# A change to a kernel

A Trainium2 kernel in raw Bass. Each change is traced through the code before it is run; then its result is given, and at the end why.

## The inputs

From the reference program:

~~~python
kernel_name = 'mk_macaron_d1_jaxref_r8_0dc3fc'
~~~

The reference program's inputs, by name, type and shape:

~~~text
L0_attn_hidden_states: float32 [16, 256, 128]
L0_attn_Wq: float32 [128, 128]
L0_attn_Wk: float32 [128, 128]
L0_attn_Wv: float32 [128, 128]
L0_attn_Wo: float32 [128, 128]
L0_ffn_gate_w: float32 [8, 128]
L0_ffn_expert_bias: float32 [8]
L0_ffn_w1: float32 [8, 128, 352]
L0_ffn_w2: float32 [8, 352, 128]
L0_ffn_w3: float32 [8, 128, 352]
~~~

## The kernel

This version passes the check below. Parts that the changes do not touch are left out, as marked.

~~~python
from contextlib import ExitStack
import concourse.bass as bass
import numpy as np
from concourse import mybir
P = 128
BATCH, SEQ, D = 16, 256, 128
HEADS, HD = 16, 8
PAIRS = HEADS // 2
EXPERTS, HIDDEN, TOP_K = 8, 352, 2
TILES = BATCH * SEQ // P
HALVES = 2
TH = TILES // HALVES
NB = BATCH // HALVES
NT = TOP_K * TH + EXPERTS - 1
NP = TOP_K * TH // 2
NS = EXPERTS - 1
NL = NP + NS
HC = -(-HIDDEN // P)
HT = HIDDEN - (HC - 1) * P
WROW = 2 * HIDDEN + HC * D
# ... lines 21 to 24 left out
RG = TH // 4
RING = 4
XR = 12
KT = TOP_K * TH
NTERM = 7
STACK = HD * NTERM
ROWS = 64
F32, BF16, I32 = mybir.dt.float32, mybir.dt.bfloat16, mybir.dt.int32
ALU, ACT, AX = mybir.AluOpType, mybir.ActivationFunctionType, mybir.AxisListType
C_ID, C_BEFORE, C_ONES = 0, P, 2 * P
# ... lines 35 to 56 left out
def wait(eng, sem, value):
    if value > 0:
        eng.wait_ge(sem, value)
def aside(sides, i):
    for side, ticks, settle in sides:
        advance(side, ticks, i)
        if i == settle:
            for _ in side:
                pass
# ... lines 66 to 72 stand in the diff
        def sem(name):
            return ctx.enter_context(nc.semaphore(name))
        X = sb("X", [P, TILES, D])
        CT = sb("CT", [P, C_END])
        WR = sb("WR", [P, WRING, WROW])
        GATE = sb("GATE", [P, EXPERTS])
        BIAS = sb("BIAS", [P, EXPERTS])
        ident = CT[:, C_ID:C_ID + P]
        ones = CT[:, C_ONES:C_ONES + P]
        stats6 = sb("stats6", [P, TH, 6])
        mean, var, rstd, rough = ([sb(f"{n}{h}", [P, TH]) for h in range(HALVES)]
                                  for n in ("mean", "var", "rstd", "rough"))
        amean, arstd = sb("amean", [P, TILES]), sb("arstd", [P, TILES])
# ... lines 86 to 92 stand in the diff
        biased, found = sb("biased", te3), sb("found", te3)
        chosen = sb("chosen", [P, TOP_K, TH, EXPERTS])
        picked = sb("picked", [P, TOP_K, TH, EXPERTS])
        colmax, total = sb("colmax", [P, TH]), sb("total", [P, TH])
        coef = sb("coef", [P, TOP_K, TH])
        et3 = [P, EXPERTS, TH]
# ... lines 99 to 109 left out
        rows = sb("rows", [P, TOP_K, TH, D])
        pos, tile_of = sb("pos", [P, KT], I32), sb("tile_of", [P, KT], I32)
        posb, tileb = sb("posb", [P, KT], BF16), sb("tileb", [P, KT], BF16)
        partb, rest = sb("partb", [P, 3, KT], BF16), sb("rest", [P, KT])
# ... lines 114 to 125 left out
        normed_rows = [nc.dram_tensor(f"normed_rows{h}", [TH * P, D], F32).ap() for h in range(HALVES)]
# ... lines 127 to 142 left out
        scratch = nc.dram_tensor("stacks", [2, 2, 2, PAIRS, HD, NTERM, SEQ], BF16).ap()
        banks = ctx.enter_context(nc.psum_tensor("banks", [P, 8, 512], F32))
        PS = [banks[:, b, :] for b in range(8)]
        s_x = [sem(f"s_x{h}") for h in range(HALVES)]
        s_const = sem("s_const")
        s_wl = [sem(f"s_wl{r}") for r in range(WRING)]
        s_half = sem("s_half")
# ... lines 150 to 155 stand in the diff
        s_xn = [sem(f"s_xn{h}") for h in range(HALVES)]
        s_hot, s_inv, s_idx, s_brow, s_scores = (sem(n) for n in ("s_hot", "s_inv", "s_idx", "s_brow", "s_scores"))
        s_xe = [sem(f"s_xe{r}") for r in range(XR)]
        s_scaled = sem("s_scaled")
        s_xt, s_xte, s_u1, s_tail, s_u3 = sem("s_xt"), sem("s_xte"), sem("s_u1"), sem("s_tail"), sem("s_u3")
        s_act, s_acttail, s_hid, s_hidtail = sem("s_act"), sem("s_acttail"), sem("s_hid"), sem("s_hidtail")
        s_y, s_ye = sem("s_y"), sem("s_ye")
        s_st = [sem(f"s_st{r}") for r in range(RING)]
        GC = 4
        s_gath = [[sem(f"s_gath{h}_{c}") for c in range(GC)] for h in range(HALVES)]
        s_comb = sem("s_comb")
        s_out = sem("s_out")
        s_xa, s_at, s_ate, s_qk, s_v, s_ve = (sem(n) for n in ("s_xa", "s_at", "s_ate", "s_qk", "s_v", "s_ve"))
        s_hi, s_res, s_mid, s_lo = (sem(n) for n in ("s_hi", "s_res", "s_mid", "s_lo"))
        s_wr = [sem(f"s_wr{q}") for q in range(2)]
        s_stack = [[sem(f"s_stack{q}_{c}") for c in range(2)] for q in range(3)]
        s_mrow = [sem(f"s_mrow{q}") for q in range(3)]
        s_s, s_max, s_nm, s_nmt, s_nmte = (sem(n) for n in ("s_s", "s_max", "s_nm", "s_nmt", "s_nmte"))
        s_sc, s_exp2, s_av, s_ove = (sem(n) for n in ("s_sc", "s_exp2", "s_av", "s_ove"))
        s_ot, s_on, s_ont, s_onte, s_proj, s_add = (sem(n) for n in ("s_ot", "s_on", "s_ont", "s_onte",
                                                                     "s_proj", "s_add"))
        s_wa, s_vzero = sem("s_wa"), sem("s_vzero")
        chain = [0]
        def link(eng, ins):
            chain[0] += 1
            ins.then_inc(s_dve, 1)
            eng.wait_ge(s_dve, chain[0])
# ... lines 183 to 190 left out
        def norm_sums(eng, h, mean):
            eng.wait_ge(s_dve, chain[0])
            link(eng, eng.tensor_tensor(msum[:], stats6[:, :, 1], stats6[:, :, 4], ALU.add))
            link(eng, eng.tensor_tensor(mdiff[:], stats6[:, :, 1], stats6[:, :, 4], ALU.subtract))
            link(eng, eng.tensor_tensor(var[h][:], stats6[:, :, 2], stats6[:, :, 5], ALU.add))
            yield
            link(eng, eng.tensor_scalar(mean, msum[:], 0.5, None, ALU.mult))
            link(eng, eng.scalar_tensor_tensor(msq[:], mdiff[:], 0.25, mdiff[:], ALU.mult, ALU.mult))
# ... lines 199 to 210 stand in the diff
                combine_part(eng, g, h, c)
                yield
                for i in range(c * TH // GC, (c + 1) * TH // GC):
                    eng.wait_ge(s_comb, GC * g + c + 1)
                    chain[0] += 1
                    eng.bn_stats(stats6[:, i, :], X[:, h * TH + i, :]).then_inc(s_dve, 1)
                yield
            tiles = slice(h * TH, (h + 1) * TH)
            yield from norm_sums(eng, h, amean[:, tiles])
# ... lines 220 to 259 stand in the diff
            yield
            link(eng, eng.tensor_tensor(score[:], weight[:], over_e(total[:, :]), ALU.mult))
            link(eng, eng.tensor_tensor(biased[:], score[:], over_t(BIAS[:, :]), ALU.add))
            yield
            for k in range(TOP_K):
                link(eng, eng.tensor_reduce(colmax[:], biased[:], AX.X, ALU.max))
# ... lines 266 to 277 left out
            eng.tensor_reduce(rowsum[:], taken[:], AX.X, ALU.add).then_inc(s_rowsum, 1)
            yield
            for k in range(TOP_K):
                link(eng, eng.tensor_tensor(picked[:, k], chosen[:, k], score[:], ALU.mult))
            yield
            link(eng, eng.tensor_reduce(coef[:], picked[:], AX.X, ALU.add))
            yield
            flat = lambda a: a[:].rearrange("p e t -> p (e t)")
            link(eng, eng.tensor_tensor_scan(flat(upto), CT[:, C_SEG:C_PART], flat(taken), 0.0,
# ... lines 287 to 292 stand in the diff
            link(eng, eng.tensor_tensor(over[:], counts.unsqueeze(2).to_broadcast(et),
                                        CT[:, C_STEP:C_TILE].unsqueeze(1).to_broadcast(et), ALU.is_gt))
            link(eng, eng.tensor_reduce(tiles_of[:], over[:], AX.X, ALU.add))
            link(eng, eng.tensor_reduce(pairs_of[:], over[:, :, 1:TH:2], AX.X, ALU.add))
            ones_e = CT[:, C_ONES:C_ONES + EXPERTS]
            link(eng, eng.tensor_tensor_scan(last_pair[:], ones_e, pairs_of[:], 0.0, ALU.mult, ALU.add))
# ... lines 299 to 308 left out
            link(eng, eng.tensor_scalar(wrapped[:], beyond[:], float(NS), -(NS + 2.0), ALU.is_ge, ALU.mult))
            link(eng, eng.tensor_tensor(beyond[:], beyond[:], wrapped[:], ALU.add))
            link(eng, eng.tensor_scalar(beyond[:], beyond[:], float(P), float(2 * NP * P), ALU.mult, ALU.add))
            link(eng, eng.scalar_tensor_tensor(beyond[:], last_pair[:], -2.0 * P, beyond[:], ALU.mult, ALU.add))
            yield
# ... lines 314 to 320 stand in the diff
            link(eng, eng.tensor_tensor(over[:], over[:], over_te(beyond), ALU.mult))
            yield
            link(eng, eng.tensor_tensor(place[:], place[:], over_te(start), ALU.add))
            link(eng, eng.tensor_tensor(place[:], place[:], over[:], ALU.add))
# ... lines 325 to 342 left out
            eng.tensor_tensor(brow[:, 0], there[:], CT[:, C_TOK:C_IOTA].unsqueeze(2).to_broadcast([P, KT, NT]),
                              ALU.mult).then_inc(s_hot, 1)
            eng.tensor_scalar(brow[:, 1], there[:], CT[:, C_PART:C_PART + 1], None, ALU.mult).then_inc(s_hot, 1)
            yield
            for c in range(4):
                part = slice(c * KT // 4, (c + 1) * KT // 4)
                shape = [P, KT // 4, P]
                eng.tensor_tensor(hot[:, part, :], iota[:].unsqueeze(1).to_broadcast(shape),
                                  posb[:, part].unsqueeze(2).to_broadcast(shape), ALU.is_equal).then_inc(s_hot, 1)
                yield
            for first, last, end in ((0, NP, last_pair), (NP, NL, last_single)):
                ne = [P, last - first, EXPERTS]
                link(eng, eng.tensor_tensor(passed[:, first:last, :],
                                            CT[:, C_TILE + first:C_TILE + last].unsqueeze(2).to_broadcast(ne),
                                            end[:, :].unsqueeze(1).to_broadcast(ne), ALU.is_ge))
            yield
# ... lines 359 to 416 stand in the diff
                    last = eng.matmul(PS[7][:, 0:2 * NT], hot[:, i, :], brow[:, 0:2, i, :],
                                      start=i == 0, stop=i == KT - 1)
# ... lines 419 to 425 stand in the diff
                for i in range(c * KT // 4, (c + 1) * KT // 4):
                    last = eng.matmul(PS[7][:, 128:128 + 3 * NT], hot[:, i, :], brow[:, 2:5, i, :],
                                      start=i == 0, stop=i == KT - 1)
                if c == 3:
# ... lines 430 to 446 stand in the diff
        def root_gpsimd(eng, n):
            eng.wait_ge(s_var, n + 1)
            eng.tensor_tensor(rough[n % 2][:], var[n % 2][:], half_power[:], ALU.pow).then_inc(s_pow, 1)
        def load_of(i):
            g, j = i // NL, i % NL
# ... lines 452 to 454 left out
            return g, l, 2, 2 * l * P
        def tiles_until(i):
# ... lines 457 to 468 stand in the diff
                eng.indirect_dma_start(xe[:, i % XR, a, :], None, normed_rows[h],
                                       bass.IndirectOffsetOnAxis(ap=idx[h][:, tile:tile + 1], axis=0))\
                   .then_inc(s_xe[i % XR], 16)
# ... lines 472 to 477 stand in the diff
                wait(eng, s_comb, GC * (g - 1) + n * GC // KT + 1)
            eng.indirect_dma_start(rows[:, k, t, :], None, slots_out[h],
                                   bass.IndirectOffsetOnAxis(ap=slot[h][:, k, t:t + 1], axis=0))\
               .then_inc(s_gath[h][t * GC // TH], 16)
        def combine_part(eng, g, h, c):
            per = TH // GC
            eng.wait_ge(s_gath[h][c], 16 * TOP_K * per * (g // HALVES + 1))
# ... lines 485 to 487 left out
            eng.scalar_tensor_tensor(xc, a, 0.5, xc, ALU.mult, ALU.add).then_inc(s_comb, 1)
# ... lines 489 to 492 left out
        def expert_sync(eng, first, last):
            lag = 2
            def weights(i):
# ... lines 496 to 499 left out
                wait(eng, s_y, i - WRING + 1)
# ... lines 501 to 512 left out
        def expert_tensor(eng, first, last, *sides):
            def turn(i):
                g, l, w, row = load_of(i)
                eng.wait_ge(s_scaled, tiles_until(i))
                wait(eng, s_xte, i)
                for a in range(w):
                    done = eng.transpose(PS[0][:, a * P:(a + 1) * P], xe[:, i % XR, a, :], ident)
                done.then_inc(s_xt, 1)
            def up(i):
# ... lines 522 to 525 left out
                wait(eng, s_act, i - 1)
                for c in range(HC - 1):
                    done = eng.matmul(PS[2 + 2 * (i % 2)][:, c * n:(c + 1) * n], WR[:, r, c * P:(c + 1) * P], x,
                                      start=True, stop=True)
                done.then_inc(s_u1, 1)
                wait(eng, s_hidtail, i)
                for k in range(2):
                    done = eng.matmul(PS[6][0:HT, k * n:(k + 1) * n],
                                      WR[:, r, (k + 1) * HIDDEN - HT:(k + 1) * HIDDEN], x, start=True, stop=True)
                done.then_inc(s_tail, 1)
                wait(eng, s_hid, i - 1)
                for c in range(HC - 1):
                    done = eng.matmul(PS[3 + 2 * (i % 2)][:, c * n:(c + 1) * n],
                                      WR[:, r, HIDDEN + c * P:HIDDEN + (c + 1) * P], x, start=True, stop=True)
                done.then_inc(s_u3, 1)
            def down(i):
# ... lines 542 to 544 left out
                wait(eng, s_ye, i)
                for a in range(w):
                    for c in range(HC):
                        k = P if c < HC - 1 else HT
                        done = eng.matmul(PS[1][:, a * D:(a + 1) * D],
# ... lines 550 to 552 left out
                done.then_inc(s_y, 1)
# ... lines 554 to 562 left out
        def expert_scalar(eng, first, last, *sides):
            def turned(i):
                g, l, w, row = load_of(i)
                eng.wait_ge(s_xt, i + 1)
                wait(eng, s_u3, i - 1)
                eng.copy(xeT[:, i % 2, 0:w * P], PS[0][:, 0:w * P]).then_inc(s_xte, 1)
            turned(first)
            for i in range(first, last + 1):
                if i < last:
                    g, l, w, row = load_of(i)
                    n = w * P
                    eng.wait_ge(s_u1, i + 1)
                    wait(eng, s_hid, i - 1)
                    eng.activation(act1[:, i % 2, 0:2 * n], PS[2 + 2 * (i % 2)][:, 0:2 * n], ACT.Silu).then_inc(s_act, 1)
                    eng.wait_ge(s_tail, i + 1)
                    eng.activation(act1[0:HT, i % 2, 2 * n:3 * n], PS[6][0:HT, 0:n], ACT.Silu).then_inc(s_acttail, 1)
                if i + 1 < last:
                    turned(i + 1)
                if i > first:
                    g, l, w, row = load_of(i - 1)
                    r = (i - 1) % RING
                    eng.wait_ge(s_y, i)
                    wait(eng, s_st[r], 16 * ((i - 1) // RING))
                    eng.copy(ye[:, r, 0:w, :].rearrange("p a d -> p (a d)"), PS[1][:, 0:w * D]).then_inc(s_ye, 1)
                aside(sides, i)
        def expert_vector(eng, first, last, *sides):
            def scaled(i):
                g, l, w, row = load_of(i)
                eng.wait_ge(s_xe[i % XR], landed(i))
                for a in range(w):
                    x, tile = xe[:, i % XR, a, :], row // P + a
                    eng.tensor_scalar(x, x, sc[g % HALVES][:, tile:tile + 1], None, ALU.mult).then_inc(s_scaled, 1)
            scaled(first)
            scaled(first + 1)
            for i in range(first, last):
# ... lines 598 to 602 left out
                wait(eng, s_y, i - 1)
                eng.tensor_tensor(hidT[0:HT, i % 2, 2 * n:3 * n], PS[6][0:HT, n:2 * n], act1[0:HT, i % 2, 2 * n:3 * n],
                                  ALU.mult).then_inc(s_hidtail, 1)
                eng.wait_ge(s_u3, i + 1)
                eng.wait_ge(s_act, i + 1)
                eng.tensor_tensor(hidT[:, i % 2, 0:2 * n], PS[3 + 2 * (i % 2)][:, 0:2 * n], act1[:, i % 2, 0:2 * n],
                                  ALU.mult).then_inc(s_hid, 1)
# ... lines 610 to 614 left out
        def attention_tensor(eng, side, ticks):
            for n in range(-3, BATCH + 1):
                ahead, nxt, now, done = (0 <= n + 3 < BATCH, 0 <= n + 1 < BATCH, 0 <= n < BATCH, 0 <= n - 1 < BATCH)
                for u in range(PAIRS):
                    if now and u == 0:
                        eng.wait_ge(s_mrow[n % 3], 32 * (n // 3 + 1))
                    for k in range(2):
                        largest = largest_scores(eng, maxima_of(n, u), k)
                        scores = head_scores(eng, n, u, k) if now else iter(())
                        for _ in range(2):
                            next(largest, None)
                            next(scores, None)
                    if u % 2 == 0 and u > 0 and now:
# ... lines 628 to 633 stand in the diff
                        wait(eng, s_ve, m)
                        wait(eng, s_nmte, n + 1)
                        wait(eng, s_add, n - 1)
# ... lines 637 to 648 stand in the diff
                            last = eng.matmul(PS[6][:, kt * P:(kt + 1) * P], xaT[:, kt * P:(kt + 1) * P], WV[:],
                                              start=True, stop=True)
                        last.then_inc(s_v, 1)
                    if nxt and u == 3:
                        eng.wait_ge(s_nm, n + 2)
                        eng.wait_ge(s_ve, min(n + 4, BATCH))
                        wait(eng, s_add, n - 1)
# ... lines 656 to 659 left out
                    if done and u in (4, 5):
                        qt = u - 4
                        eng.wait_ge(s_ove, 2 * n)
                        if u == 4:
                            eng.wait_ge(s_ve, min(n + 4, BATCH))
                            eng.wait_ge(s_nmte, min(n + 2, BATCH))
                            wait(eng, s_add, n - 1)
# ... lines 667 to 671 left out
                    if done and u == 6:
                        eng.wait_ge(s_on, 2 * n)
                        for qt in range(2):
                            last = eng.transpose(PS[6][:, qt * P:(qt + 1) * P], on[:, qt, :], ident)
                        last.then_inc(s_ont, 1)
                    if done and u == 7:
                        eng.wait_ge(s_onte, n)
                        for qt in range(2):
                            last = eng.matmul(PS[6][:, qt * P:(qt + 1) * P], onT[:, qt * P:(qt + 1) * P], WO[:],
# ... lines 681 to 686 stand in the diff
            m, pair = todo
            q, f = m % 3, 2 * (PAIRS * m + pair) + e
            if pair % 4 == 0 and e == 0:
                eng.wait_ge(s_stack[q][pair // 4], 64 * (m // 3 + 1))
            wait(eng, s_max, f - 1)
            rows = slice(ROWS * e, ROWS * e + STACK)
# ... lines 693 to 697 left out
        def head_scores(eng, n, u, k):
            e, q, f = 1 - k, n % 3, 2 * (PAIRS * n + u) + k
            wait(eng, s_exp2, f - 2)
            rows = slice(ROWS * e, ROWS * e + STACK + 2)
# ... lines 702 to 706 left out
        def values(eng, n, g):
            eng.wait_ge(s_exp2, 2 * (PAIRS * n + 2 * g + 2))
            if g == 0:
                eng.wait_ge(s_ve, n + 1)
            if g % 2 == 0:
                wait(eng, s_ove, 2 * n + g // 2)
# ... lines 713 to 719 left out
        def attention_scalar(eng, side, ticks):
            for n in range(-3, BATCH + 1):
                ahead, nxt, now, done = (0 <= n + 3 < BATCH, 0 <= n + 1 < BATCH, 0 <= n < BATCH, 0 <= n - 1 < BATCH)
                for u in range(PAIRS):
                    if now:
                        wait(eng, s_av, PAIRS // 2 * n + u // 2 - 1)
# ... lines 726 to 730 left out
                    if u == 1 and done:
                        read_values(eng, n - 1, 1)
                    if u == 5 and now:
                        read_values(eng, n, 0)
                    if u == 0 and ahead:
# ... lines 736 to 741 stand in the diff
                            eng.wait_ge(s_wr[n % 2], 64 * ((n + 2) // 2 + 1))
                        eng.copy(split[:, :, 0, :], PS[6][:, :].rearrange("p (s n) -> p s n", s=2)).then_inc(s_hi, 1)
                    if u == 2 and ahead:
                        eng.wait_ge(s_res, n + 4)
                        eng.copy(split[:, :, 1, :], resid[:, :, :]).then_inc(s_mid, 1)
                        q = (n + 3) % 4
                        eng.wait_ge(s_v, n + 4)
# ... lines 749 to 754 stand in the diff
                            eng.wait_ge(s_mrow[n % 3], 32 * (n // 3 + 1))
                        eng.copy(nmT[:], PS[6][0:4 * PAIRS, :].bitcast(BF16)[:, 0:SEQ]).then_inc(s_nmte, 1)
                    if u == 6 and done:
                        eng.wait_ge(s_ont, n)
# ... lines 759 to 764 stand in the diff
            eng.copy(oT[:, 2 * i:2 * i + 2, :].rearrange("p c n -> p (c n)"), PS[5][:, :]).then_inc(s_ove, 1)
        def normed_pair(eng, n):
            wait(eng, s_at, n)
            for i in range(2):
                t = 2 * n + i
                eng.tensor_scalar(xa[:, i, :], X[:, t, :], amean[:, t:t + 1], arstd[:, t:t + 1],
                                  ALU.subtract, ALU.mult).then_inc(s_xa, 1)
        def attention_vector(eng, side, ticks):
            normed_pair(eng, 0)
            for n in range(-3, BATCH + 1):
                ahead, nxt, now, done = (0 <= n + 3 < BATCH, 0 <= n + 1 < BATCH, 0 <= n < BATCH, 0 <= n - 1 < BATCH)
                for u in range(PAIRS):
                    if u == 2 and ahead:
                        eng.wait_ge(s_hi, n + 4)
                        eng.tensor_tensor(resid[:], PS[6][:, :].rearrange("p (s n) -> p s n", s=2),
                                          split[:, :, 0, :], ALU.subtract).then_inc(s_res, 1)
                    todo = maxima_of(n, u)
                    if todo is not None:
                        m, pair = todo
                        for e in range(2):
                            f = 2 * (PAIRS * m + pair) + e
                            eng.wait_ge(s_s, f + 1)
                            if pair == 0 and e == 0:
                                wait(eng, s_nm, m)
                            eng.tensor_reduce(mx[:, :, e, pair], PS[3 + e][:, :].rearrange("p (q n) -> p q n", q=2),
                                              AX.X, ALU.max).then_inc(s_max, 1)
                    if u == 2 and ahead:
                        eng.wait_ge(s_mid, n + 4)
                        eng.tensor_tensor(split[:, :, 2, :], resid[:], split[:, :, 1, :], ALU.subtract).then_inc(s_lo, 1)
                    if u == 2 and nxt:
                        eng.wait_ge(s_max, 2 * PAIRS * (n + 2))
                        wait(eng, s_nmt, n + 1)
# ... lines 797 to 799 left out
                        eng.scalar_tensor_tensor(n4[:, :, 1, :], m4, -1.0, n4[:, :, 0, :], ALU.mult,
                                                 ALU.subtract).then_inc(s_nm, 1)
                    if u in (4, 5) and done:
# ... lines 803 to 806 left out
                        wait(eng, s_ont, n - 1)
                        eng.tensor_tensor(on[:, qt, :].rearrange("p (a d) -> p a d", d=HD), sums[:, :, 0:HD],
                                          rsum[:, qt, :].unsqueeze(2).to_broadcast([P, HEADS, HD]),
                                          ALU.mult).then_inc(s_on, 1)
                    if u == 6 and 0 <= n + 4 < BATCH:
                        normed_pair(eng, n + 4)
                    if u == 7 and done:
                        eng.wait_ge(s_proj, n)
                        xb = X[:, 2 * n - 2:2 * n, :]
                        eng.tensor_tensor(xb, PS[6][:, 0:SEQ].rearrange("p (q n) -> p q n", q=2), xb,
                                          ALU.add).then_inc(s_add, 1)
                    advance(side, ticks, PAIRS * n + u)
        def attention_sync(eng):
            for n in range(-3, BATCH):
# ... lines 821 to 823 left out
                if 0 <= n + 1 < BATCH:
                    m = n + 1
                    eng.wait_ge(s_nmte, m + 1)
# ... lines 827 to 829 left out
                if n + 3 < BATCH:
# ... lines 831 to 835 left out
                    flat = scratch[w].rearrange("s e r d t n -> s (e r d) t n")
                    for s, reps in ((0, 2), (1, 3)):
                        parts = 6 // reps
                        eng.dma_start(flat[s, :, 0:6, :].rearrange("c (a b) n -> c a (b n)", a=reps),
                                      split[:, s, 0:parts, :].rearrange("c b n -> c (b n)").unsqueeze(1)
                                      .to_broadcast([P, reps, parts * SEQ])).then_inc(s_wr[w], 16)
                    eng.dma_start(flat[0, :, 6, :], split[:, 0, 0, :]).then_inc(s_wr[w], 16)
                    eng.dma_start(flat[1, :, 6, :], split[:, 1, 2, :]).then_inc(s_wr[w], 16)
        def stack(eng, m, c):
            q, w = m % 3, m % 2
            eng.wait_ge(s_wr[w], 64 * (m // 2 + 1))
            wait(eng, s_sc, 2 * (PAIRS * (m - 3) + 4 * (c + 1)))
# ... lines 848 to 852 left out
                       .then_inc(s_stack[q][c], 16)
# ... lines 854 to 864 stand in the diff
            expert_sync(sp, 0, HALVES * NL)
            attention_sync(sp)
            expert_sync(sp, HALVES * NL, 2 * HALVES * NL)
            for h in range(HALVES):
                for c in range(GC):
                    tiles = slice(h * TH + c * TH // GC, h * TH + (c + 1) * TH // GC)
                    sp.wait_ge(s_comb, GC * (HALVES + h) + c + 1)
                    sp.dma_start(ov[:, tiles, :], X[:, tiles, :]).then_inc(s_out, 16)
            sp.wait_ge(s_out, 16 * HALVES * GC)
        @block.gpsimd
        def _(pool):
            pool.memset(half_power[:], -0.5).then_inc(s_half, 1)
# ... lines 877 to 882 stand in the diff
                    pool.wait_ge(s_vzero, 2 * q + e + 1)
# ... lines 884 to 889 left out
            for g in (0, 2):
                for j in range(NL):
# ... lines 892 to 904 stand in the diff
                    gather_in(pool, g + 1, j)
# ... lines 906 to 910 left out
                    gather_out(pool, g + 1, n)
# ... lines 912 to 923 stand in the diff
            return 2 if i >= 0 else 0
        def idle(ticks):
            for _ in range(ticks):
# ... lines 927 to 957 stand in the diff
            link(dve, dve.tensor_copy(identb[:], ident))
            link(dve, dve.tensor_copy(iota[:], CT[:, C_IOTA:C_END]))
            dve.wait_ge(s_x[0], 16)
            for _ in route_norm(dve, 0, 0):
                pass
            for _ in route_vector(dve, 0, 0):
                pass
# ... lines 965 to 971 stand in the diff
            side = chained(finish_half(dve, 1, 1, 3),
                           idle(SIDE - 2 * GC - 4), route_norm(dve, 4, 0),
                           route_vector(dve, 2, 0))
            attention_vector(dve, side, in_attention)
            for _ in side:
                pass
# ... lines 978 to 984 stand in the diff
            for _ in combine(dve, 3, 1):
                pass
def chained(*programs):
    for p in programs:
        yield from p
def kernel(L0_attn_hidden_states, L0_attn_Wq, L0_attn_Wk, L0_attn_Wv, L0_attn_Wo, L0_ffn_gate_w,
# ... lines 991 to 993 left out
    def turned(w):
        return np.ascontiguousarray(np.asarray(w).T)
# ... lines 996 to 998 left out
    def by_expert(w1, w2, w3):
        w1, w2, w3 = (np.asarray(w) for w in (w1, w2, w3))
        rows = np.zeros((EXPERTS, P, WROW), np.float32)
        rows[:, :, 0:HIDDEN] = w1
        rows[:, :, HIDDEN:2 * HIDDEN] = w3
        for c in range(HC):
            part = w2[:, c * P:(c + 1) * P, :]
            rows[:, 0:part.shape[1], 2 * HIDDEN + c * D:2 * HIDDEN + (c + 1) * D] = part
# ... lines 1007 to 1012 stand in the diff
        "experts": by_expert(L0_ffn_w1, L0_ffn_w2, L0_ffn_w3), "consts": constants(),
# ... lines 1014 to 1021 left out
~~~

## The check

Each version is built for the chip and then run in the instruction-level simulator with its race detector on. The run must end, and the outputs must be finite and agree with the reference within bounds. A version can fail by a data race, a semaphore race, a deadlock, NaN or inf, wrong values, a read of memory that it has not written, or a refusal by the build. The simulator fills memory that was never written with NaN and refuses most reads of bytes that still belong to an earlier tile. The race detector takes semaphore waits and drains, with what follows from them, as order. Queue order serves between TensorE's matmuls and transposes, except in the row-tile case below; on another engine it does not order a compute instruction's write after an earlier compute instruction's read, whatever the distance. It also counts as data races, when nothing orders them, two engines on one PSUM bank and 32-partition quadrant, reads included; two matmuls from different row tiles of one tiling mode into one bank and quadrant; and two Pool instructions in which different Q7 cores both read or both write the same 16 partitions, the cores being counted from each operand's start partition. A wait on an engine's compute instruction covers its earlier compute instructions. Most reads of SBUF or PSUM bytes last written under another tensor's name are refused, padding included.

## Change 1, to the kernel above

~~~diff
--- before.py
+++ after.py
@@ -66,7 +66,7 @@
 def advance(side, ticks, i):
     for _ in range(ticks(i)):
         next(side, None)
-def build(nc, x, wq, wk, wv, wo, gate, bias, experts, consts, out):
+def build(nc, x, xt, wq, wk, wv, wo, gate, bias, experts, consts, out):
     with ExitStack() as ctx:
         def sb(name, shape, dt=F32):
             return ctx.enter_context(nc.sbuf_tensor(name, shape, dt))
@@ -86,7 +86,9 @@
         msum, mdiff, msq, rr = (sb(n, [P, TH]) for n in ("msum", "mdiff", "msq", "rr"))
         half_power = sb("half_power", [P, TH])
         xn = sb("xn", [P, TH, D])
-        xrT = sb("xrT", [P, 4, P])
+        xrT = sb("xrT", [P, SEQ])
+        raw = sb("raw", [P, EXPERTS * (1 + TILES)])
+        gsum = raw[:, 0:EXPERTS]
         logits = sb("logits", [P, TH, EXPERTS])
         te3 = [P, TH, EXPERTS]
         shifted, weight, score = sb("shifted", te3), sb("weight", te3), sb("score", te3)
@@ -150,6 +152,8 @@
         s_dve = sem("s_dve")
         s_var, s_pow = sem("s_var"), sem("s_pow")
         s_xr, s_rt, s_rte, s_lg = sem("s_xr"), sem("s_rt"), sem("s_rte"), sem("s_lg")
+        s_lge, s_rstd = sem("s_lge"), sem("s_rstd")
+        s_xtr = [sem(f"s_xtr{h}") for h in range(HALVES)]
         s_shift, s_exp = sem("s_shift"), sem("s_exp")
         s_rowsum, s_count = sem("s_rowsum"), sem("s_count")
         s_slot, s_expert, s_lgread = sem("s_slot"), sem("s_expert"), sem("s_lgread")
@@ -199,12 +203,17 @@
             link(eng, eng.tensor_scalar(var[h][:], var[h][:], 1.0 / D, LN_EPS, ALU.mult, ALU.add))
             eng.tensor_tensor(var[h][:], var[h][:], msq[:], ALU.add).then_inc(s_var, 1)
             yield
-        def norm_root(eng, n, h, rstd):
+        def norm_root(eng, n, h, rstd, done=None):
             yield
             eng.wait_ge(s_pow, n + 1)
             link(eng, eng.tensor_tensor(rr[:], rough[h][:], rough[h][:], ALU.mult))
             link(eng, eng.scalar_tensor_tensor(rr[:], rr[:], -0.5, var[h][:], ALU.mult, ALU.mult))
-            link(eng, eng.scalar_tensor_tensor(rstd, rr[:], 1.5, rough[h][:], ALU.add, ALU.mult))
+            last = eng.scalar_tensor_tensor(rstd, rr[:], 1.5, rough[h][:], ALU.add, ALU.mult)
+            if done is None:
+                link(eng, last)
+            else:
+                last.then_inc(done, 1)
+                eng.wait_ge(done, (0, 1, 4, 5).index(n) + 1)
             yield
         def finish_half(eng, g, h, n):
             for c in range(GC):
@@ -220,40 +229,23 @@
             yield from norm_root(eng, n, h, arstd[:, tiles])
         def route_norm(eng, n, h):
             yield from norm_stats(eng, h, X[:, h * TH:(h + 1) * TH, :], mean[h][:])
-            yield from norm_root(eng, n, h, rstd[h][:])
+            yield from norm_root(eng, n, h, rstd[h][:], s_rstd)
         def route_vector(eng, g, h):
             xh = X[:, h * TH:(h + 1) * TH, :]
-            def normed(k):
-                if g:
-                    eng.wait_ge(s_xn[(g - 1) % HALVES], 16 * RG * ((g - 1) // HALVES + 1))
-                for i in range(4 * k, 4 * k + 4):
-                    eng.tensor_scalar(xn[:, i, :], xh[:, i, :], mean[h][:, i:i + 1], rstd[h][:, i:i + 1],
-                                      ALU.subtract, ALU.mult).then_inc(s_xr, 1)
-            normed(0)
-            for k in range(RG):
-                if k:
-                    eng.wait_ge(s_lg, RG * g + k)
-                    eng.tensor_copy(logits[:, 4 * k - 4:4 * k, :],
-                                    PS[7][:, 0:4 * EXPERTS].rearrange("p (t e) -> p t e", e=EXPERTS))\
-                       .then_inc(s_lgread, 1)
-                if k + 1 < RG:
-                    normed(k + 1)
-                for _ in range(6):
-                    yield
-            eng.wait_ge(s_lg, RG * (g + 1))
-            eng.tensor_copy(logits[:, TH - 4:TH, :],
-                            PS[7][:, 0:4 * EXPERTS].rearrange("p (t e) -> p t e", e=EXPERTS))\
-               .then_inc(s_lgread, 1)
-            eng.wait_ge(s_lgread, (RG + 2) * g + RG)
+            eng.wait_ge(s_lge, (1, 2, 2 + NB, 2 + BATCH)[g])
             over_e = lambda a: a.unsqueeze(2).to_broadcast([P, TH, EXPERTS])
             over_t = lambda a: a.unsqueeze(1).to_broadcast([P, TH, EXPERTS])
             rev = over_t(CT[:, C_REV:C_STEP])
+            link(eng, eng.tensor_tensor(shifted[:], over_e(mean[h][:, :]), over_t(gsum), ALU.mult))
+            half = raw[:, EXPERTS * (1 + h * TH):EXPERTS * (1 + (h + 1) * TH)].rearrange("p (t e) -> p t e", e=EXPERTS)
+            link(eng, eng.tensor_tensor(shifted[:], half, shifted[:], ALU.subtract))
+            yield
+            link(eng, eng.tensor_tensor(logits[:], shifted[:], over_e(rstd[h][:, :]), ALU.mult))
             link(eng, eng.tensor_reduce(colmax[:], logits[:], AX.X, ALU.max))
             yield
             eng.tensor_tensor(shifted[:], logits[:], over_e(colmax[:, :]), ALU.subtract).then_inc(s_shift, 1)
-            yield
-            yield
-            yield
+            for _ in range(10):
+                yield
             eng.wait_ge(s_exp, g + 1)
             link(eng, eng.tensor_reduce(total[:], weight[:], AX.X, ALU.add))
             link(eng, eng.reciprocal(total[:], total[:]))
@@ -287,6 +279,15 @@
                                              ALU.mult, ALU.add))
             link(eng, eng.tensor_tensor(place[:], upto[:], taken[:], ALU.subtract))
             yield
+            flat_coef = coef[:].rearrange("p k t -> p (k t)")
+            link(eng, eng.tensor_copy(partb[:, 0], flat_coef))
+            link(eng, eng.tensor_tensor(rest[:], flat_coef, partb[:, 0], ALU.subtract))
+            link(eng, eng.tensor_copy(partb[:, 1], rest[:]))
+            yield
+            link(eng, eng.tensor_tensor(rest[:], rest[:], partb[:, 1], ALU.subtract))
+            link(eng, eng.tensor_copy(partb[:, 2], rest[:]))
+            for _ in range(7):
+                yield
             eng.wait_ge(s_count, g + 1)
             before, counts = PS[7][:, 0:EXPERTS], PS[7][:, EXPERTS:2 * EXPERTS]
             et = [P, EXPERTS, TH]
@@ -314,7 +315,7 @@
             link(eng, eng.scalar_tensor_tensor(start[:], start[:], 2.0 * P, before, ALU.mult, ALU.add))
             eng.scalar_tensor_tensor(limit[:], pairs_of[:], 2.0 * P, before, ALU.mult, ALU.subtract)\
                .then_inc(s_lgread, 1)
-            eng.wait_ge(s_lgread, (RG + 2) * g + RG + 1)
+            eng.wait_ge(s_lgread, 2 * g + 1)
             yield
             over_te = lambda a: a[:, :].unsqueeze(2).to_broadcast(et)
             link(eng, eng.tensor_tensor(over[:], place[:], over_te(limit), ALU.is_ge))
@@ -359,58 +360,47 @@
             link(eng, eng.tensor_reduce(expert_f[:], passed[:], AX.X, ALU.add))
             link(eng, eng.tensor_scalar(expert_f[:], expert_f[:], float(EXPERTS - 1), None, ALU.min))
             eng.tensor_copy(expert[h][:], expert_f[:]).then_inc(s_expert, 1)
-            yield
+            for _ in range(7):
+                yield
             eng.wait_ge(s_inv, g + 1)
             ids = PS[7][:, 0:2 * NT].rearrange("p (v j) -> p j v", v=2)
             link(eng, eng.tensor_reduce(id_f[:], ids, AX.X, ALU.add))
             link(eng, eng.tensor_scalar(id_f[:], id_f[:], -float(P), 0.0, ALU.add, ALU.max))
             eng.tensor_copy(idx[h][:], id_f[:]).then_inc(s_idx, 1)
             yield
-            flat_coef = coef[:].rearrange("p k t -> p (k t)")
-            link(eng, eng.tensor_copy(partb[:, 0], flat_coef))
-            link(eng, eng.tensor_tensor(rest[:], flat_coef, partb[:, 0], ALU.subtract))
-            link(eng, eng.tensor_copy(partb[:, 1], rest[:]))
-            link(eng, eng.tensor_tensor(rest[:], rest[:], partb[:, 1], ALU.subtract))
-            link(eng, eng.tensor_copy(partb[:, 2], rest[:]))
-            yield
             for v in range(3):
                 eng.tensor_tensor(brow[:, 2 + v], there[:], partb[:, v].unsqueeze(2).to_broadcast([P, KT, NT]),
                                   ALU.mult).then_inc(s_brow, 1)
                 yield
-            for _ in range(3):
+            for _ in range(8):
                 yield
             eng.wait_ge(s_scores, g + 1)
             sums = PS[7][:, 128:128 + 3 * NT].rearrange("p (v j) -> p v j", v=3)
             eng.tensor_reduce(sc[h][:], sums.rearrange("p v j -> p j v"), AX.X, ALU.add).then_inc(s_lgread, 1)
-            eng.wait_ge(s_lgread, (RG + 2) * (g + 1))
-            yield
+            eng.wait_ge(s_lgread, 2 * (g + 1))
+            yield
+        def raw_logits(eng, h, where):
+            eng.wait_ge(s_xtr[h], 16)
+            flat = rows[:].rearrange("p k t d -> p (k t d)")
+            if h == 0:
+                eng.matmul(where[:, 0:EXPERTS], ones, GATE[:], start=True, stop=True)
+            for i in range(TH):
+                c = EXPERTS * (i + 1 - h)
+                last = eng.matmul(where[:, c:c + EXPERTS], flat[:, (h * TH + i) * P:(h * TH + i + 1) * P], GATE[:],
+                                  start=True, stop=True)
+            last.then_inc(s_lg, 1)
         def route_tensor(eng, g):
-            for _ in range(10):
-                yield
-            for k in range(RG):
-                eng.wait_ge(s_xr, TH * g + 4 * k + 4)
-                wait(eng, s_lgread, (RG + 2) * g + k)
-                for i in range(4):
-                    last = eng.transpose(PS[7][:, i * P:(i + 1) * P], xn[:, 4 * k + i, :], ident)
-                last.then_inc(s_rt, 1)
-                yield
-                yield
-                eng.wait_ge(s_rte, RG * g + k + 1)
-                for i in range(4):
-                    last = eng.matmul(PS[7][:, i * EXPERTS:(i + 1) * EXPERTS], xrT[:, i, :], GATE[:],
-                                      start=True, stop=True)
-                last.then_inc(s_lg, 1)
-                for _ in range(4):
-                    yield
-            for _ in range(12):
+            for _ in range(36):
                 yield
             eng.wait_ge(s_rowsum, g + 1)
+            wait(eng, s_lge, min(g + 1, 2))
+            wait(eng, s_lgread, 2 * g)
             eng.matmul(PS[7][:, 0:EXPERTS], CT[:, C_BEFORE:C_BEFORE + P], rowsum[:], start=True, stop=True)
             eng.matmul(PS[7][:, EXPERTS:2 * EXPERTS], ones, rowsum[:], start=True, stop=True)\
                .then_inc(s_count, 1)
-            for _ in range(17):
-                yield
-            eng.wait_ge(s_lgread, (RG + 2) * g + RG + 1)
+            for _ in range(24):
+                yield
+            eng.wait_ge(s_lgread, 2 * g + 1)
             for c in range(4):
                 eng.wait_ge(s_hot, 6 * g + 3 + c)
                 for i in range(c * KT // 4, (c + 1) * KT // 4):
@@ -419,7 +409,7 @@
                 if c == 3:
                     last.then_inc(s_inv, 1)
                 yield
-            for _ in range(6):
+            for _ in range(8):
                 yield
             eng.wait_ge(s_brow, 3 * (g + 1))
             for c in range(4):
@@ -430,17 +420,8 @@
                     last.then_inc(s_scores, 1)
                 yield
         def route_scalar(eng, g):
-            for _ in range(11):
-                yield
-            for k in range(RG):
-                eng.wait_ge(s_rt, RG * g + k + 1)
-                wait(eng, s_lg, RG * g + k)
-                eng.copy(xrT[:].rearrange("p t n -> p (t n)"), PS[7]).then_inc(s_rte, 1)
-                h = g % HALVES
-                eng.dma_start(normed_rows[h].rearrange("(t p) d -> p t d", p=P)[:, 4 * k:4 * k + 4, :],
-                              xn[:, 4 * k:4 * k + 4, :]).then_inc(s_xn[h], 16)
-                for _ in range(6 if k + 1 < RG else 5):
-                    yield
+            for _ in range(16):
+                yield
             eng.wait_ge(s_shift, g + 1)
             eng.activation(weight[:], shifted[:], ACT.Exp).then_inc(s_exp, 1)
             yield
@@ -457,12 +438,25 @@
             return sum(load_of(k)[2] for k in range(i + 1))
         def landed(i):
             return 16 * sum(load_of(k)[2] for k in range(i % XR, i + 1, XR))
+        def normed_gpsimd(eng, n):
+            h = n % HALVES
+            eng.wait_ge(s_rstd, n + 1)
+            for c in range(2):
+                if n:
+                    eng.wait_ge(s_xn[(n - 1) % HALVES], 32 * ((n - 1) // HALVES + 1))
+                for i in range(c * TH // 2, (c + 1) * TH // 2):
+                    eng.tensor_scalar(xn[:, i, :], X[:, h * TH + i, :], mean[h][:, i:i + 1], rstd[h][:, i:i + 1],
+                                      ALU.subtract, ALU.mult).then_inc(s_xr, 1)
+                part = slice(c * TH // 2, (c + 1) * TH // 2)
+                eng.wait_ge(s_xr, TH * n + (c + 1) * TH // 2)
+                eng.dma_start(normed_rows[h].rearrange("(t p) d -> p t d", p=P)[:, part, :], xn[:, part, :])\
+                   .then_inc(s_xn[h], 16)
         def gather_in(eng, g, j):
             i, h = g * NL + j, g % HALVES
             _, l, w, row = load_of(i)
             if j == 0:
                 eng.wait_ge(s_idx, g + 1)
-                eng.wait_ge(s_xn[h], 16 * RG * (g // HALVES + 1))
+                eng.wait_ge(s_xn[h], 32 * (g // HALVES + 1))
             wait(eng, s_xt, i - XR + 1)
             for a in range(w):
                 tile = row // P + a
@@ -472,6 +466,7 @@
         def gather_out(eng, g, n):
             h, t, k = g % HALVES, n // TOP_K, n % TOP_K
             if n == 0:
+                eng.wait_ge(s_lg, 2)
                 for r in range(RING):
                     eng.wait_ge(s_st[r], 16 * len(range(r, (g + 1) * NL, RING)))
             if n % (KT // GC) == 0:
@@ -628,6 +623,8 @@
                         values(eng, n, u // 2 - 1)
                     if u == 0 and done:
                         values(eng, n - 1, PAIRS // 2 - 1)
+                    if u == 0 and n >= 2:
+                        turn_raw(eng, n - 2)
                     if ahead and u == 0:
                         m = n + 3
                         eng.wait_ge(s_xa, 2 * (m + 1))
@@ -637,12 +634,17 @@
                         for i in range(2):
                             last = eng.transpose(PS[6][:, i * P:(i + 1) * P], xa[:, i, :], ident)
                         last.then_inc(s_at, 1)
+                    if u == 3 and n >= 2:
+                        eng.wait_ge(s_lge, n + 1)
                     if ahead and u == 1:
                         eng.wait_ge(s_ate, n + 4)
+                        wait(eng, s_rte, n - 1)
                         for part, w in enumerate((WQ, WK)):
                             last = eng.matmul(PS[6][:, part * SEQ:(part + 1) * SEQ], w[:], xaT[:],
                                               start=True, stop=True)
                         last.then_inc(s_qk, 1)
+                    if u == 2 and n >= 2:
+                        gate_raw(eng, n - 2)
                     if ahead and u == 2:
                         eng.wait_ge(s_res, n + 4)
                         for kt in range(2):
@@ -681,6 +683,20 @@
                                               start=True, stop=True)
                         last.then_inc(s_proj, 1)
                     advance(side, ticks, PAIRS * n + u)
+        def turn_raw(eng, m):
+            eng.wait_ge(s_add, m + 1)
+            eng.wait_ge(s_ve, min(m + 5, BATCH))
+            eng.wait_ge(s_nmte, min(m + 3, BATCH))
+            for i in range(2):
+                last = eng.transpose(PS[6][:, SEQ + i * P:SEQ + (i + 1) * P], X[:, 2 * m + i, :], ident)
+            last.then_inc(s_rt, 1)
+        def gate_raw(eng, m):
+            eng.wait_ge(s_rte, m + 1)
+            eng.wait_ge(s_res, min(m + 6, BATCH))
+            for i in range(2):
+                c = SEQ + i * EXPERTS
+                last = eng.matmul(PS[6][:, c:c + EXPERTS], xrT[:, i * P:(i + 1) * P], GATE[:], start=True, stop=True)
+            last.then_inc(s_lg, 1)
         def largest_scores(eng, todo, e):
             if todo is None:
                 return
@@ -736,6 +752,8 @@
                         eng.wait_ge(s_at, n + 4)
                         wait(eng, s_v, n + 3)
                         eng.copy(xaT[:], PS[6][:, 0:SEQ]).then_inc(s_ate, 1)
+                    if u == 0 and n >= 2:
+                        raw_turned(eng, n - 2)
                     if u == 1 and ahead:
                         eng.wait_ge(s_qk, n + 4)
                         if n + 2 >= 0:
@@ -749,6 +767,8 @@
                         wait(eng, s_av, PAIRS // 2 * n)
                         eng.copy(V1[q][:, :, :, 0:HD],
                                  PS[6][:, 0:2 * P].rearrange("p (k a d) -> p k a d", k=2, d=HD)).then_inc(s_ve, 1)
+                    if u == 2 and n >= 2:
+                        raw_read(eng, n - 2)
                     if u == 3 and nxt:
                         eng.wait_ge(s_nmt, n + 2)
                         if n >= 0:
@@ -759,6 +779,14 @@
                         wait(eng, s_proj, n - 1)
                         eng.copy(onT[:], PS[6][:, 0:SEQ]).then_inc(s_onte, 1)
                     advance(side, ticks, PAIRS * n + u)
+        def raw_turned(eng, m):
+            eng.wait_ge(s_rt, m + 1)
+            eng.wait_ge(s_lg, m + 2)
+            eng.copy(xrT[:], PS[6][:, SEQ:2 * SEQ]).then_inc(s_rte, 1)
+        def raw_read(eng, m):
+            eng.wait_ge(s_lg, m + 3)
+            c = EXPERTS * (1 + 2 * m)
+            eng.copy(raw[:, c:c + 2 * EXPERTS], PS[6][:, SEQ:SEQ + 2 * EXPERTS]).then_inc(s_lge, 1)
         def read_values(eng, n, i):
             eng.wait_ge(s_av, PAIRS // 2 * n + 2 * (i + 1))
             wait(eng, s_ot, 2 * n)
@@ -854,11 +882,15 @@
         @block.sync
         def _(sp):
             xv = x.rearrange("(t p) d -> p t d", p=P)
+            sp.dma_start(X[:, 0:TH, :], xv[:, 0:TH, :]).then_inc(s_x[0], 16)
             sp.dma_start(CT[:], consts).then_inc(s_const, 16)
-            sp.dma_start(X[:, 0:TH, :], xv[:, 0:TH, :]).then_inc(s_x[0], 16)
+            turned_x = rows[:].rearrange("p k t d -> p (k t d)")
+            half = TH * P
+            sp.dma_start(turned_x[:, 0:half], xt[:, 0:half]).then_inc(s_xtr[0], 16)
             sp.dma_start(GATE[:], gate).then_inc(s_const, 16)
             sp.dma_start(BIAS[:], bias.partition_broadcast(P)).then_inc(s_const, 16)
             sp.dma_start(X[:, TH:TILES, :], xv[:, TH:TILES, :]).then_inc(s_x[1], 16)
+            sp.dma_start(turned_x[:, half:], xt[:, half:]).then_inc(s_xtr[1], 16)
             for w, a in ((WQ, wq), (WK, wk), (WV, wv), (WO, wo)):
                 sp.dma_start(w[:], a).then_inc(s_wa, 16)
             ov = out.rearrange("(t p) d -> p t d", p=P)
@@ -877,6 +909,7 @@
             pool.wait_ge(s_half, 1)
             root_gpsimd(pool, 0)
             pool.wait_ge(s_pow, 1)
+            normed_gpsimd(pool, 0)
             for q in range(3):
                 for e in range(2):
                     pool.memset(KS[q][ROWS * e + STACK // 32 * 32:ROWS * (e + 1)], 1.0).then_inc(s_vzero, 1)
@@ -892,13 +925,16 @@
                     gather_in(pool, g, j)
                     if g == 0 and j == 5:
                         root_gpsimd(pool, 1)
+                    if g == 0 and j == 9:
+                        normed_gpsimd(pool, 1)
                     if g == 2 and j == XR - 1:
                         root_gpsimd(pool, 5)
-                for j in range(XR):
+                        normed_gpsimd(pool, 3)
+                for j in range(XR + 2):
                     gather_in(pool, g + 1, j)
                 n = 0
-                for j in range(XR, NL):
-                    for _ in range(3):
+                for j in range(XR + 2, NL):
+                    for _ in range(4):
                         if n < KT:
                             gather_out(pool, g, n)
                             n += 1
@@ -912,12 +948,13 @@
                 if g == 0:
                     root_gpsimd(pool, 3)
                     root_gpsimd(pool, 4)
+                    normed_gpsimd(pool, 2)
         def none(i):
             return 0
         def early(g):
-            return lambda i: 6 if g * NL <= i < (g + 1) * NL else 0
+            return lambda i: 4 if g * NL <= i < (g + 1) * NL else 0
         def late(g):
-            return lambda i: int(i - g * NL in (8, 10, 12, 14, 16, 18, 21, 22))
+            return lambda i: 2 * int(i - g * NL in (9, 13, 17, 21))
         def in_attention(i):
             if i < PAIRS * (NB + 1):
                 return int(i >= 2 * PAIRS)
@@ -927,31 +964,43 @@
                 yield
         @block.scalar
         def _(act):
+            act.wait_ge(s_lg, 1)
+            act.copy(raw[:, 0:EXPERTS * (TH + 1)], PS[7][:, 0:EXPERTS * (TH + 1)]).then_inc(s_lge, 1)
+            act.wait_ge(s_lg, 2)
+            act.copy(raw[:, EXPERTS * (TH + 1):], PS[0][:, 0:EXPERTS * TH]).then_inc(s_lge, 1)
             for _ in route_scalar(act, 0):
                 pass
-            expert_scalar(act, 0, HALVES * NL, (route_scalar(act, 1), early(0), NL - 3))
+            expert_scalar(act, 0, HALVES * NL, (route_scalar(act, 1), early(0), NL - 2))
             side = chained(idle(SIDE), route_scalar(act, 2))
             attention_scalar(act, side, in_attention)
+            raw_turned(act, BATCH - 1)
+            raw_read(act, BATCH - 1)
             for _ in side:
                 pass
-            expert_scalar(act, HALVES * NL, 2 * HALVES * NL, (route_scalar(act, 3), early(2), 3 * NL - 3))
+            expert_scalar(act, HALVES * NL, 2 * HALVES * NL, (route_scalar(act, 3), early(2), 3 * NL - 2))
         @block.tensor
         def _(pe):
             pe.wait_ge(s_const, 48)
+            raw_logits(pe, 0, PS[7])
+            raw_logits(pe, 1, PS[0])
             for _ in route_tensor(pe, 0):
                 pass
-            expert_tensor(pe, 0, HALVES * NL, (route_tensor(pe, 1), early(0), NL - 3))
+            pe.wait_ge(s_lge, 2)
+            expert_tensor(pe, 0, HALVES * NL, (route_tensor(pe, 1), early(0), NL - 2))
             pe.wait_ge(s_wa, 64)
             pe.wait_ge(s_vzero, 14)
             pe.wait_ge(s_ye, HALVES * NL)
             side = chained(idle(SIDE), route_tensor(pe, 2))
             attention_tensor(pe, side, in_attention)
+            turn_raw(pe, BATCH - 1)
+            gate_raw(pe, BATCH - 1)
             for _ in side:
                 pass
             pe.wait_ge(s_exp2, 2 * PAIRS * BATCH)
             pe.wait_ge(s_ove, 2 * BATCH)
             pe.wait_ge(s_add, BATCH)
-            expert_tensor(pe, HALVES * NL, 2 * HALVES * NL, (route_tensor(pe, 3), early(2), 3 * NL - 3))
+            pe.wait_ge(s_lge, BATCH + 2)
+            expert_tensor(pe, HALVES * NL, 2 * HALVES * NL, (route_tensor(pe, 3), early(2), 3 * NL - 2))
         @block.vector
         def _(dve):
             dve.wait_ge(s_const, 48)
@@ -965,7 +1014,7 @@
             dve.wait_ge(s_x[1], 16)
             done = finish_half(dve, 0, 0, 2)
             expert_vector(dve, 0, HALVES * NL,
-                          (chained(route_norm(dve, 1, 1), route_vector(dve, 1, 1)), early(0), NL - 3),
+                          (chained(route_norm(dve, 1, 1), route_vector(dve, 1, 1)), early(0), NL - 2),
                           (done, late(1), -1))
             for _ in done:
                 pass
@@ -978,7 +1027,7 @@
             dve.wait_ge(s_add, BATCH)
             done = combine(dve, 2, 0)
             expert_vector(dve, HALVES * NL, 2 * HALVES * NL,
-                          (chained(route_norm(dve, 5, 1), route_vector(dve, 3, 1)), early(2), 3 * NL - 3),
+                          (chained(route_norm(dve, 5, 1), route_vector(dve, 3, 1)), early(2), 3 * NL - 2),
                           (done, late(3), -1))
             for _ in done:
                 pass
@@ -1007,6 +1056,7 @@
         return rows
     arrays = {
         "x": np.ascontiguousarray(L0_attn_hidden_states).reshape(BATCH * SEQ, D),
+        "xt": turned(np.asarray(L0_attn_hidden_states).reshape(BATCH * SEQ, D)),
         "wq": by_parity(L0_attn_Wq), "wk": by_parity(L0_attn_Wk),
         "wv": turned(L0_attn_Wv), "wo": turned(L0_attn_Wo),
         "gate": turned(L0_ffn_gate_w), "bias": np.ascontiguousarray(L0_ffn_expert_bias),
~~~

### Trace

**Step 1. The hunks, in order.**
- `build` gains `xt`.
- `xrT` becomes [P, 256]. `raw` is new, [P, 264], and `gsum` is its first 8 columns.
- `s_lge`, `s_rstd` and `s_xtr[0..1]` are new.
- `norm_root` can end on `s_rstd` instead of `link`.
- `route_vector` loses `normed` and the PS[7] logit copies. Logits come from `raw`. The `partb`/`rest` work moves before `s_count`, and `s_lgread` now counts 2 per group.
- `raw_logits` is new (PS[7], PS[0]). `route_tensor` and `route_scalar` shrink.
- `normed_gpsimd` writes `xn` and `normed_rows`. `s_xn` thresholds become 32.
- `gather_out` waits on `s_lg`.
- Attention gains `turn_raw`, `gate_raw`, `raw_turned` and `raw_read` on PS[6][256:512].
- SP loads `xt` into `rows`. Tick rates, settle points and Pool order change.

**Step 2. Shapes and algebra.** TH=16, NL=23, KT=32, NT=39. `rows` flattened holds 2·16·128 = 4096 columns, which equals the 4096 tokens of `xt`, and tile t sits at t·128. For h=0 the matmuls fill PS[7][0:136], with the gate sum in 0:8. For h=1, `c = EXPERTS * (i + 1 - h)` gives 0..120 in PS[0]. ACT copies 136 and then 128 columns, 264 in all. rstd·(raw − mean·gsum) equals the gate applied to (x−mean)·rstd. The SBUF change is +1056 −1024 = 32 bytes.

**Step 3. Are the start-up reads covered?** GATE and `ones` need `s_const` 48, which sums all three DMAs. `rows` needs `s_xtr[h]` 16. ACT reads PS[7] after `s_lg` 1, while PE works in PS[0], another bank. PE reuses PS[7] only after `wait(eng, s_lge, min(g + 1, 2))`, and PS[0] only after `pe.wait_ge(s_lge, 2)`. The first gather into `rows` is held by `eng.wait_ge(s_lg, 2)`, which follows every matmul reading it.

**Step 4. `s_rstd`.** The last op of `norm_root` increments it, and n=0,1,4,5 give 1,2,3,4. DVE waits for the value itself, so `chain` stays consistent. Pool waits n+1 for its own n=0..3. `mean[h]` was produced earlier on DVE and is covered by the same wait.

**Step 5. Pool normalising.** The `xn` rewrite waits 32·((n−1)//2+1): n=1 waits `s_xn[0]`≥32, n=2 `s_xn[1]`≥32, n=3 `s_xn[0]`≥64. Two DMAs of 16 per n make these the full sums, so the Trainium skill's DMA page warning about partial counts of shared DMA semaphores is met. Each DMA out follows `s_xr` = 16n+8 or 16n+16. Does `combine_part` write X while Pool still reads it? `combine_part` needs `s_gath`, whose DMAs Pool issues after its own `s_xr` wait. The same chain covers later writes of `mean` and `rstd`. The operands are SBUF only, as GpSimd requires.

**Step 6. Can Pool block?** `normed_gpsimd(pool, 1)` at j=9 needs DVE's `route_norm(1)`. That needs `s_pow` 2, given at j=5. DVE gets there in its first few iterations, using only loads already gathered. In the next phase 14 gathers precede the gather-outs; i=36 needs `s_xt`≥25. Output gathers 0..7 end after load 37, which needs `s_xt`≥26, while DVE first asks for them at iteration 32. The last, n=31, follows load 43 (`s_xt`≥32), and DVE asks at 44. If `combine` yields once per part, parts 0 and 1 are asked at 3NL+9, needing `s_xt`≥3NL+5, and parts 2 and 3 at 3NL+13, needing 3NL+9. No cycle appears.

**Step 7. PS[6], n=2.** `turn_raw(0)` waits `s_add`≥1, `s_ve`≥5, `s_nmte`≥3, the last readers of iteration 1. PE then transposes `xa` into the same bank. Does ACT read columns 256:512 during that? ACT first waits `s_at` ≥ n+4 for the `xaT` copy, and only then runs `raw_turned`. PE's Q/K matmuls overwrite the whole bank, held by `wait(eng, s_rte, n - 1)` = 1. `gate_raw(0)` waits `s_res`≥6, so the ACT and DVE reads of Q/K are over. ACT's `raw_read` follows its `s_v` wait, so the V matmuls are finished. The next PE write, at u=3, stands behind `s_lge`≥n+1 = 3, exactly `raw_read(0)`.

**Step 8. Middle and end.** At n=14 nothing is ahead; `s_res` caps at 16 and `s_rte`≥13 guards the gate matmul. At n=16, u=3, the wait is 17, given by `raw_read(14)`. After the loop, `turn_raw(15)` waits 16, 16, 16; `raw_turned` waits `s_lg`≥17; `raw_read` makes `s_lge` 18, matching `BATCH + 2`. The `xrT` rewrite is held by `s_lg`≥m+2, the previous gate matmul.

**Step 9. Attention deadlock?** g=2 on DVE waits `s_lge`≥10, from `raw_read(7)` at n=9, u=2. PE's part needs `s_res`≥13, which DVE issues in u=2 of n=9 before `advance`. If SIDE is the 56 ticks reached by i=71 (its definition is left out), the visible yields of `route_norm` (at least four, taking `norm_stats` to run `norm_sums`) put the wait at i=74 or later, after that work. X tiles 14 and 15 are added at i=71, before the norm begins.

**Step 10. Tick alignment.** Relative to the `s_exp` wait, PE's rowsum wait moves from +10 to +16 and DVE's count wait by +8. Is the difference of 2 a danger? The zero points need checking: PE moved later by 6 and DVE by 8, so DVE still asks after PE supplies. The `s_inv` supply moves +13 against a request at +14. `s_brow` is supplied +13 and asked +15. `s_scores` is supplied +15 and asked +18. Each request keeps or gains slack.

**Step 11. Settle at NL−2.** If `scaled(i + 2)` stands in the left-out lines, iteration 21 touches load 23 before its `aside`, so `sc[1]` must exist after 21·4 = 84 ticks. PE's last score matmul is at tick 76. DVE's request lies near 77, inferred in part from left-out lines. That fits narrowly. Lines 266-277 and 325-342 hide the exact yields.

**Step 12. Moved `partb`.** The previous group's readers are the `brow` ops, covered by DVE's wait on `s_scores`, which PE raises after `s_brow`. `coef` is ready by `link`. Any use of `rest` in lines 325-342 is not visible. The `id_f` read of PS[7] precedes `brow` on DVE, and PE waits `s_brow` before writing that bank again. The start of the next group waits `s_lgread`≥2g.

**Step 13. Other rewrites.** `raw` columns for half 1 are written while DVE reads half 0, so they are disjoint. `gsum` is never rewritten. `normed_rows[0]` is rewritten after `s_rstd` 3, which follows all group-0 gathers. The new logit order differs only in fp32 rounding, so a near-tie could in principle flip, as under any rounding.

**Step 14. Weighing.** No certain fault was found. The riskiest new access is ACT's read of PS[6][256:512] beside PE's writes into the same bank. It is closed by ACT's `s_at` and `s_v` waits, `wait(eng, s_rte, n - 1)` and `eng.wait_ge(s_lge, n + 1)`. The remaining doubt is the narrow tick margin of step 11. The forecast is a pass.

Verdict before the run: it passes the check (chance of passing: 80 in 100).

### Result

The version passed the check.

## Why change 1 passed

A near version deadlocked:

~~~text
DeadlockException: Deadlock detected!
simulate(): machine quiescent with 25 timeline(s) still parked — deadlock:
  core 0 I-1183: parked on SemWait { wait: SyncWait { sync_type: semaphore, id: 196, ant_name: Some("s_nmte"), wait_mode: sem_ge_imm, wait_value: Some(16), wait_reg: None }, receive_overhead_ns: 0 }
  core 0 I-12497: parked on SemWait { wait: SyncWait { sync_type: semaphore, id: 132, ant_name: Some("s_scores"), wait_mode: sem_ge_imm, wait_value: Some(3), wait_reg: None }, receive_overhead_ns: 7 }
[cut]
~~~

From that version to this one:

~~~diff
--- before.py
+++ after.py
@@ -245,5 +245,5 @@
             yield
             eng.tensor_tensor(shifted[:], logits[:], over_e(colmax[:, :]), ALU.subtract).then_inc(s_shift, 1)
-            for _ in range(9):
+            for _ in range(10):
                 yield
             eng.wait_ge(s_exp, g + 1)
@@ -287,5 +287,5 @@
             link(eng, eng.tensor_tensor(rest[:], rest[:], partb[:, 1], ALU.subtract))
             link(eng, eng.tensor_copy(partb[:, 2], rest[:]))
-            for _ in range(5):
+            for _ in range(7):
                 yield
             eng.wait_ge(s_count, g + 1)
@@ -361,5 +361,5 @@
             link(eng, eng.tensor_scalar(expert_f[:], expert_f[:], float(EXPERTS - 1), None, ALU.min))
             eng.tensor_copy(expert[h][:], expert_f[:]).then_inc(s_expert, 1)
-            for _ in range(6):
+            for _ in range(7):
                 yield
             eng.wait_ge(s_inv, g + 1)
@@ -373,5 +373,5 @@
                                   ALU.mult).then_inc(s_brow, 1)
                 yield
-            for _ in range(7):
+            for _ in range(8):
                 yield
             eng.wait_ge(s_scores, g + 1)
@@ -391,5 +391,5 @@
             last.then_inc(s_lg, 1)
         def route_tensor(eng, g):
-            for _ in range(37):
+            for _ in range(36):
                 yield
             eng.wait_ge(s_rowsum, g + 1)
@@ -399,5 +399,5 @@
             eng.matmul(PS[7][:, EXPERTS:2 * EXPERTS], ones, rowsum[:], start=True, stop=True)\
                .then_inc(s_count, 1)
-            for _ in range(23):
+            for _ in range(24):
                 yield
             eng.wait_ge(s_lgread, 2 * g + 1)
@@ -421,5 +421,5 @@
                 yield
         def route_scalar(eng, g):
-            for _ in range(15):
+            for _ in range(16):
                 yield
             eng.wait_ge(s_shift, g + 1)
~~~

The easiest place to break was the hand-placed schedule in which DVE's `eng.wait_ge(s_scores, g + 1)` must not come up before PE's turn to issue the score matmuls while PE still needs further main work of DVE to get there. Inside attention both engines run routing as a side program. A DVE side wait that comes up too soon also stops DVE's attention work. PE needs that work, for instance through `wait(eng, s_max, f - 1)`, before it reaches its own later tick.

The near version parked on `s_scores` with value 3, which is DVE's wait for g=2. In both versions PE issues those matmuls after 75 yields: 37+23 and 36+24 both give 60, then 4, 8 and 3. The passing version delays DVE's request by 1+2+1+1 = 5 ticks, through `range(10)`, `range(7)`, `range(7)` and `range(8)`.

Against the kernel before the change, measured from DVE's `s_exp` wait, the near version moved supply by +16 and request by only +14. The passing version moves them by +15 and +18.

The other parked wait, `s_nmte` at 16, is likely the SP wait `eng.wait_ge(s_nmte, m + 1)` with m=15. It starves because DVE never reaches the `s_nm` that leads to it. The cut message does not show where PE stood. The deciding rule comes from the code: each engine's stream is in order, so a parked side wait holds everything behind it.

On a chip. No chip run of this version is shown, and a pass in the simulator leaves that open.

The trace in hindsight. The forecast was right. Step 10 decided it by comparing the supply and request shifts for each semaphore. Recounted, its figures hold: rowsum +6 and count +8, `s_inv` +13 and +14, `s_brow` +13 and +15, `s_scores` +15 and +18. Step 9 rested on a guessed value of SIDE and an assumed `norm_stats`. Step 11 inferred `scaled(i + 2)` and a request near tick 77 from left-out lines. Step 6 assumed the yields of `combine`. The run settles that these schedules end without deadlock and that the PS[6] sharing raises no race in the simulator. It does not show the exact margins.

To carry over. When yields are moved in side programs that run on several in-order engines, recount for each semaphore the tick of the supply and the tick of the request, and check that no request comes up earlier while the supplier still needs the waiting engine's main work.
